# A change to a kernel

A Trainium2 kernel in raw Bass. Each change is traced through the code before it is run; then its result is given, and at the end why.

## The inputs

From the reference program:

~~~python
kernel_name = 'mk_perceiver_d1_seqx_r8_4116b9'
~~~

The reference program's inputs, by name, type and shape:

~~~text
x: float32 [4, 128, 128]
ctx_1024: float32 [4, 2048, 128]
mask_BxS2_bf1: bool [4, 2048]
L0_xattn_ln1_s: float32 [128]
L0_xattn_ln1_b: float32 [128]
L0_xattn_lnc_s: float32 [128]
L0_xattn_lnc_b: float32 [128]
L0_xattn_Wq: float32 [128, 1024]
L0_xattn_Wkv: float32 [128, 2048]
L0_xattn_null_kv: float32 [2, 64]
L0_xattn_Wo: float32 [1024, 128]
L0_xattn_lno_s: float32 [128]
L0_xattn_lno_b: float32 [128]
L0_attn_Wq: float32 [128, 128]
L0_attn_bq: float32 [128]
L0_attn_Wk: float32 [128, 128]
L0_attn_bk: float32 [128]
L0_attn_Wv: float32 [128, 128]
L0_attn_bv: float32 [128]
L0_attn_Wo: float32 [128, 128]
L0_attn_norm_w: float32 [8]
L0_ffn_ln_g: float32 [128]
L0_ffn_ln_b: float32 [128]
L0_ffn_attn_w: float32 [128, 128]
L0_ffn_attn_b: float32 [128]
L0_ffn_gate_w: float32 [128, 8]
L0_ffn_w1: float32 [8, 128, 512]
L0_ffn_b1: float32 [8, 512]
L0_ffn_w2: float32 [8, 512, 128]
L0_ffn_b2: float32 [8, 128]
L0_ffn_next_w: float32 [128, 128]
L0_ffn_next_b: float32 [128]
~~~

## The kernel

This version passes the check below. Parts that the changes do not touch are left out, as marked.

~~~python
from contextlib import ExitStack
import numpy as np
import concourse.bass as bass
from concourse import mybir
ALU = mybir.AluOpType
ACT = mybir.ActivationFunctionType
AX_X = mybir.AxisListType.X
F32 = mybir.dt.float32
F16 = mybir.dt.float16
U8 = mybir.dt.uint8
P = 128
B = 4
NCTX = 2048
JT = NCTX // P
NT = B * JT
H, DH = 16, 64
HT = H * DH // P
NHEADS = B * H
# ... lines 19 to 26 left out
WSCALE = 64.0
W = B * P
(V_LN1S, V_LN1B, V_LNCS, V_LNCB, V_G, V_B, V_AB, V_NK, V_NV, V_B1) = range(10)
# ... lines 30 to 34 left out
def build(nc, x, ctx_in, mask, Wq, Wkv, Wo, w1, w2, vectors, spread, squares, rope, out):
    with ExitStack() as ctx:
# ... lines 37 to 39 left out
        def S(name):
            if name not in sems:
                sems[name] = ctx.enter_context(nc.semaphore(name))
            return sems[name]
        cx = sb("cx", [P, NT, P])
        cs = sb("cs", [P, 3, 4, JT, P], F16)
        qh = sb("qh", [P, NHEADS * P], F16)
# ... lines 47 to 50 left out
        ring = sb("ring", [P, 6144])
        pT = ring[:, :].bitcast(F16).rearrange("p (s w t q) -> p s w t q", s=3, w=2, t=JT)
        absorb = sb("absorb", [P, H, P])
        wvo = sb("wvo", [P, H, P + 1])
        xnT = sb("xnT", [P, W])
        osb = sb("osb", [P, 2, P])
# ... lines 57 to 79 stand in the diff
        mrow8 = sb("mrow8", [NT, P], U8)
        mcol = sb("mcol", [P, NT])
        mless = sb("mless", [P, NT])
        ident = sb("ident", [P, P])
# ... lines 84 to 87 left out
        awT = sb("awT", [P, 4 * P])
# ... lines 89 to 99 left out
        nullm = sb("nullm", [P, H])
        nk4 = sb("nk4", [P, 1])
        nvb = sb("nvb", [P, P])
        c0 = sb("c0", [P, P])
# ... lines 104 to 119 left out
        nneg = sb("nneg", [P, NHEADS])
# ... lines 121 to 126 left out
        ps = ctx.enter_context(nc.psum_tensor("ps", [P, 8, 512], F32))
        psf = ps[:, :, :].rearrange("p a n -> p (a n)")
        REGION = [psf[:, 1024 * r:1024 * (r + 1)] for r in range(3)]
        PAIR4 = psf[:, 2048:3072]
        PAIR6 = psf[:, 3072:4096]
        SC = REGION[0:2]
        absf = absorb[:, :, :].rearrange("p h d -> p (h d)")
        qhf, qlf = qh[:, :].bitcast(F32), ql[:, :].bitcast(F32)
        def four(flat):
            return flat.rearrange("p (b n) -> p b n", b=B)
# ... lines 137 to 143 stand in the diff
        stT = ring[:, 2048:4096].bitcast(F16).rearrange("p (b s g n) -> p b s g n", b=B, s=2, g=4)
        patt = [ring[:, at:at + 1024] for at in (4096, 5120, 0, 1024)]
        hb = pw[:, 0:2].rearrange("p a n -> p (a n)")
        hg = pw[:, 2:4].rearrange("p a n -> p (a n)")
# ... lines 148 to 154 left out
        def by_parity(banks):
            return banks.rearrange("p (o j n) -> p o j n", o=2, n=P)
        def of_head(flat, h):
            return flat.rearrange("p (b h n) -> p h b n", b=B, h=H)[:, h]
        def o_bank(h):
            return 6 + h % 2
# ... lines 161 to 168 stand in the diff
        def _(sp):
            sp.dma_start(vrow, vectors).then_inc(S("vec_in"), 16)
            sp.dma_start(mrow8[:, :], mask.rearrange("b (t p) -> (b t) p", p=P)).then_inc(S("mask_in"), 16)
            sp.dma_start(cx[:, 0:JT // 2, :],
# ... lines 173 to 175 left out
            sp.dma_start(aw_in, squares[M_AW:M_NEXT].rearrange("k p n -> p k n")).then_inc(S("aw_in"), 16)
            sp.dma_start(rowb[:, :], spread.partition_broadcast(P)).then_inc(S("row_in"), 16)
# ... lines 178 to 180 left out
            def rotate(b, lo):
                if b == 0 and lo == 0:
                    sp.wait_ge(S("c0_hi_act"), 1)
                    sp.wait_ge(S("c0_hi_dve"), 1)
                elif b == 0:
                    sp.wait_ge(S("c0_lo"), 1)
                elif lo == 0:
                    sp.wait_ge(S("c_cast"), b)
                    sp.wait_ge(S("c_hi"), b)
                else:
                    sp.wait_ge(S("c_lo"), b)
                sp.dma_start_transpose(
# ... lines 193 to 220 stand in the diff
            sp.dma_start(rp[:, :], rope).then_inc(S("late_in"), 16)
# ... lines 222 to 232 stand in the diff
            sp.wait_ge(S("stored"), 16)
        @block.gpsimd
        def _(gp):
            n = [0]
            def step(ins):
                n[0] += 1
                ins.then_inc(S("gp_step"), 1)
                gp.wait_ge(S("gp_step"), n[0])
# ... lines 241 to 248 left out
            G.memset(wvo[:, :, P:P + 1], 0.0).then_inc(S("wvo_zero"), 1)
            gp.wait_ge(S("wvo_zero"), 1)
            G.memset(wvo[0:1, :, P:P + 1], 1.0).then_inc(S("wvo_pick"), 1)
            step(G.memset(mhalf[:, :], -0.5))
            G.tensor_copy(ident16[:, :], ident[:, :]).then_inc(S("ident16"), 1)
            gp.wait_ge(S("wo_in"), 16)
            step(G.tensor_tensor(wo_sum[:, :, :], wo[:, 0:4, :], wo[:, 4:8, :], ALU.add))
# ... lines 256 to 263 stand in the diff
                    unit = 2 * i + half
                    keys = slice(half * UK, (half + 1) * UK)
                    gp.wait_ge(S("ph_ready"), unit + 1)
                    G.tensor_tensor(pl[:, i % 2, keys], pw[:, unit % 4, :], ph[:, i % 2, keys],
                                    ALU.subtract).then_inc(S("pl_ready"), 1)
            def ln_columns(b):
                scale, shift = ln_col[:, b, 0, :], ln_col[:, b, 1, :]
                gp.wait_ge(S("ln_stats"), b)
# ... lines 272 to 275 left out
                G.tensor_scalar(shift, shift, -1.0, 0.0, op0=ALU.mult, op1=ALU.add).then_inc(S("ln_cols"), 1)
            def rsqrt(name, s_, dst, src, scale, e, w):
                gp.wait_ge(S(name + "_var"), s_ + 1)
# ... lines 279 to 282 left out
            def cross_part(s_):
                gp.wait_ge(S("rope_ready"), 1)
                gp.wait_ge(S("qkv_ready"), s_ + 1)
                c3 = cross.rearrange("p (m d) -> p m d", d=D2)
                q3 = qk[:, s_ * 512:(s_ + 1) * 512].rearrange("p (m d) -> p m d", d=D2)
                for k in range(2):
                    G.tensor_tensor(c3[:, :, k::2], q3[:, :, 1 - k::2],
                                    sinw[:, k::2].unsqueeze(1).to_broadcast([P, DH, 4]), ALU.mult).then_inc(S("cross"), 1)
            def causal_cut(hb_):
                gp.wait_ge(S("squared"), hb_ + 1)
                pv = patt[hb_ % 4].rearrange("p (h q) -> p h q", h=8)
                G.affine_select(out=pv, in_=pv, compare_op=ALU.is_ge, fill=0.0, base=0,
# ... lines 295 to 312 stand in the diff
            causal_cut(0)
            causal_cut(1)
            cross_part(1)
            causal_cut(2)
# ... lines 317 to 320 left out
        def _(act):
            act.dma_start(x_sb[:, :, :], x.rearrange("b t d -> t b d")).then_inc(S("x_in"), 16)
            act.dma_start(wq, Wq).then_inc(S("wq_in"), 16)
            act.dma_start(wkv, Wkv).then_inc(S("wkv_in"), 16)
            act.dma_start(wo, Wo.rearrange("(t p) n -> p t n", p=P)).then_inc(S("wo_in"), 16)
            def root(name, dst, src, e, scale=1.0):
                act.wait_ge(S(name + "_var"), 1)
                A.activation(dst, src, ACT.Sqrt, bias=eps[:, e:e + 1], scale=scale).then_inc(S(name + "_sd"), 1)
            root("x", sd2[:, :], mv2[:, :, 1], 3, 1.0 + 1e-6)
            act.wait_ge(S("wqT_mm"), 1)
            A.activation(wqT, PAIR4.rearrange("p (t n) -> p t n", t=HT), ACT.Copy).then_inc(S("wqT_ready"), 1)
            act.wait_ge(S("xnT_mm"), 1)
            A.activation(xnT[:, :], ps[:, 6, :], ACT.Identity, bias=col[:, V_LN1B:V_LN1B + 1],
# ... lines 334 to 339 stand in the diff
                last = A.activation(cx[:, t, :], cx[:, t, :], ACT.Identity, bias=nmr[:, t:t + 1], scale=rmask[:, t:t + 1])
# ... lines 341 to 357 stand in the diff
                    unit = 2 * i + half
                    if unit >= 4:
                        act.wait_ge(S("pl_ready"), unit - 3)
                    A.activation(pw[:, unit % 4, :], REGION[unit % 3], ACT.Exp,
                                 bias=negm[:, i:i + 1]).then_inc(S("p32_ready"), 1)
                for half in range(2):
                    unit = 2 * i + half
                    act.wait_ge(S("p32_ready"), unit + 1)
                    if i >= 2 and half == 0:
                        act.wait_ge(S(f"phT{i % 2}"), 16 * (i // 2))
                    A.activation(ph[:, i % 2, half * UK:(half + 1) * UK], pw[:, unit % 4, :], ACT.Copy).then_inc(S("ph_ready"), 1)
            def null_exps(g):
                act.wait_ge(S("null_arg"), 4 * g + 4)
                A.activation(pnull[:, 4 * g:4 * g + 4], pnull[:, 4 * g:4 * g + 4], ACT.Exp).then_inc(S("pnull"), 1)
# ... lines 372 to 393 stand in the diff
            def root_rms(s_):
                act.wait_ge(S("rms_var"), s_ + 1)
                v = rms[:, s_ * DH:(s_ + 1) * DH]
                A.activation(v, v, ACT.Sqrt, bias=eps[:, 2:3], scale=1.0 / D2).then_inc(S("rms_sd"), 1)
            def second_copies(s_):
                act.wait_ge(S("st_hi"), s_ + 1)
                b2 = slice(2 * s_, 2 * s_ + 2)
                A.activation(st[:, b2, 0, :, 2 * D2:3 * D2], st[:, b2, 0, :, 0:D2], ACT.Copy).then_inc(S("st_copy"), 1)
                A.activation(st[:, b2, 1, :, D2:2 * D2], st[:, b2, 1, :, 0:D2], ACT.Copy).then_inc(S("st_copy"), 1)
            def parts_T(b):
                act.wait_ge(S("stT_mm"), b + 1)
                A.activation(stT[:, b].rearrange("p s g n -> p (s g n)"), ps[:, ST_BANK[b], :].bitcast(F16),
                             ACT.Copy).then_inc(S(f"stT{b}"), 1)
            def values(s_):
# ... lines 408 to 411 left out
                for k in range(4):
                    A.activation(vz5[:, 2 * s_:2 * s_ + 2, :, k * (32 + D2):k * (32 + D2) + D2],
                                 v5[:, 2 * s_:2 * s_ + 2, :, k, :], ACT.Copy).then_inc(S("vz_ready"), 1)
            def square_pattern(hb_):
                act.wait_ge(S("s2_mm"), hb_ + 1)
                if hb_ >= 4:
                    act.wait_ge(S("z_mm"), hb_ - 3)
                A.activation(patt[hb_ % 4], SC[hb_ % 2], ACT.Square, scale=wm[:, 2:3]).then_inc(S("squared"), 1)
            for i in range(NHEADS):
# ... lines 421 to 442 stand in the diff
            parts_T(0)
            parts_T(1)
            act.wait_ge(S("wm_ready"), 1)
# ... lines 446 to 456 left out
            A.activation(sd3[:, :], mv2[:, :, 1], ACT.Sqrt, bias=eps[:, 4:5], scale=1.0 + 1e-5).then_inc(S("wh_sd"), 1)
            root("x2", sd2[:, :], mv2[:, :, 1], 0)
            for c in range(4):
                act.wait_ge(S("hb_ready"), c + 1)
                for dst in (hgh, hg):
                    A.activation(dst[:, c * 512:(c + 1) * 512], hb[:, c * 512:(c + 1) * 512], ACT.Gelu).then_inc(S("hg_ready"), 1)
            act.wait_ge(S("fo_ready"), 1)
            A.activation(fg, fo, ACT.Gelu).then_inc(S("fg_ready"), 1)
        @block.vector
        def _(dve):
            n = [0]
            def step(ins):
                n[0] += 1
                ins.then_inc(S("dve_step"), 1)
            def settle():
                dve.wait_ge(S("dve_step"), n[0])
            def done(ins, name, c=1):
                ins.then_inc(S(name), 1)
                dve.wait_ge(S(name), c)
# ... lines 476 to 487 left out
            def normalise(dst, src, r, ready, tiles=range(B)):
                for t in tiles:
                    V.tensor_scalar(dst[:, t, :], src[:, t, :], mv2[:, t, 0:1], r[:, t:t + 1],
                                    op0=ALU.subtract, op1=ALU.mult).then_inc(S(ready), 1)
# ... lines 492 to 506 left out
            V.tensor_scalar(lmat[:, 1:P], dmat[:, 1:P], V_col(col, V_LNCS), None, op0=ALU.mult).then_inc(S("lmat"), 1)
            dve.wait_ge(S("mask_mm"), 1)
            V.tensor_copy(mcol[:, :], ps[:, 7, 0:NT]).then_inc(S("mask_col"), 1)
            one_over(rs2, sd2, "x")
            normalise(xn, x_sb, rs2, "xn_ready")
            dve.wait_ge(S("mask_col"), 1)
# ... lines 513 to 528 stand in the diff
            step(V.tensor_tensor(rmask[:, :], rs[:, :], mcol[:, 0:JT], ALU.mult))
            settle()
            step(V.scalar_tensor_tensor(out=nmr[:, :], in0=mv[:, :, 0], scalar=-1.0, in1=rmask[:, :], op0=ALU.mult, op1=ALU.mult))
            settle()
            dve.sem_inc(S("c_scale"), 1)
            first8, last8 = slice(0, JT // 2), slice(JT // 2, JT)
            for t in range(JT // 2, JT):
                step(V.tensor_scalar(cx[:, t, :], cx[:, t, :], mv[:, t, 0:1], rmask[:, t:t + 1], op0=ALU.subtract, op1=ALU.mult))
            settle()
            step(V.tensor_copy(c_of(0, 0)[:, last8, 1:P], cx[:, last8, 1:P]))
# ... lines 539 to 559 stand in the diff
                                       in1=of_head(qh[:, :], h), op0=ALU.add, op1=ALU.subtract).then_inc(S("ql_ready"), 1)
            def query_both(h, bank):
                dve.wait_ge(S("g_mm"), h + 1)
                V.tensor_scalar(of_head(qh[:, :], h), four(ps[:, bank, :]), qbias[:, 0:1], None,
# ... lines 564 to 574 stand in the diff
                for t in range(t0, t1):
                    step(V.bn_stats(stats_b[:, t, :], cx[:, b * JT + t, :]))
            def ln_moments(b):
                settle()
# ... lines 579 to 581 left out
                dve.sem_inc(S("ln_stats"), 1)
            def lo_tiles(b, part):
# ... lines 584 to 586 left out
                t0 = 8 * part
                V.tensor_tensor(c_of(b, 1)[:, t0:t0 + 8, :], cx[:, b * JT + t0:b * JT + t0 + 8, :],
                                c_of(b, 0)[:, t0:t0 + 8, :], ALU.subtract).then_inc(S("c_sub"), 1)
                if part == 1:
                    dve.wait_ge(S("c_sub"), 2 * b)
                    V.memset(c_of(b, 1)[:, :, 0:1], 0.0).then_inc(S("c_lo"), 1)
# ... lines 593 to 603 stand in the diff
                    unit = 2 * i + half
                    dve.wait_ge(S("s_mm"), unit + 1)
                    V.tensor_reduce(mx[:, i % 2, half:half + 1], REGION[unit % 3], op=ALU.max, axis=AX_X,
# ... lines 607 to 610 left out
            def null_arg(i):
                dve.wait_ge(S("m_ready"), i + 1)
                V.tensor_scalar(pnull[:, i:i + 1], negm[:, i:i + 1], nneg[:, i:i + 1], None,
                                op0=ALU.subtract).then_inc(S("null_arg"), 1)
            def sum_out(h):
# ... lines 616 to 618 left out
                V.tensor_copy(osb[:, h % 2, :], ps[:, o_bank(h), 0:P]).then_inc(S("o_out"), 1)
            def add_head(h):
# ... lines 621 to 629 left out
                V.scalar_tensor_tensor(out=y3[:, b, :], in0=zh[:, 0:P], scalar=rden[:, h:h + 1],
                                       in1=y3[:, b, :] if h % H else c0[:, :], op0=ALU.mult,
                                       op1=ALU.add).then_inc(S("y_acc"), 1)
            def two(s_):
                return range(2 * s_, 2 * s_ + 2)
            def out_norm(s_):
                dve.wait_ge(S("y_acc"), 2 * H * (s_ + 1))
# ... lines 637 to 654 left out
            def tokens_out(s_, bank):
                dve.wait_ge(S("uT_mm"), s_ + 1)
                V.tensor_copy(uT[:, s_ * 2 * P:(s_ + 1) * 2 * P], ps[:, bank, 0:2 * P]).then_inc(S("uT_ready"), 1)
# ... lines 658 to 674 left out
            def projected(s_, bank):
                q = qk[:, s_ * 512:(s_ + 1) * 512]
                dve.wait_ge(S("qkv_mm"), s_ + 1)
                done(V.tensor_tensor(q.rearrange("p (b n) -> p b n", b=2), ps[:, bank, :].rearrange("p (b n) -> p b n", b=2),
                                     bqkv[:, 0:2 * P].unsqueeze(1).to_broadcast([P, 2, 2 * P]), ALU.add), "qkv_ready", s_ + 1)
            def values_out(s_, part):
                dve.wait_ge(S("val_mm"), s_ + 1)
                V.tensor_tensor(val[:, s_ * 2 * P:(s_ + 1) * 2 * P].rearrange("p (b n) -> p b n", b=2),
                                part.rearrange("p (b n) -> p b n", b=2),
                                bqkv[:, 2 * P:3 * P].unsqueeze(1).to_broadcast([P, 2, P]), ALU.add).then_inc(S("val_ready"), 1)
            def rope_cos(s_):
                q = qk[:, s_ * 512:(s_ + 1) * 512]
                step(V.tensor_tensor(rotated(s_), q.rearrange("p (m d) -> p m d", d=D2),
                                     cosw[:, :].unsqueeze(1).to_broadcast([P, DH, D2]), ALU.mult))
            def rope_squares(s_):
                dve.wait_ge(S("qk_squared"), s_ + 1)
                V.tensor_reduce(rms[:, s_ * DH:(s_ + 1) * DH], qk_sq.rearrange("p (m d) -> p m d", d=D2), op=ALU.add,
                                axis=AX_X).then_inc(S("rms_var"), 1)
            def rope_cross(s_):
                rr = rotated(s_)
                dve.wait_ge(S("cross"), 2 * s_ + 2)
                settle()
                step(V.tensor_tensor(rr, rr, cross.rearrange("p (m d) -> p m d", d=D2), ALU.add))
# ... lines 698 to 705 left out
            def rope_parts(s_):
                dve.wait_ge(S("st_clear"), 1)
                b2 = slice(2 * s_, 2 * s_ + 2)
                r5 = qk_r.rearrange("p (b s h d) -> p b s h d", b=B, s=2, h=H2)[:, b2]
                s5 = st[:, b2]
# ... lines 711 to 737 stand in the diff
                    den_column(i // H + (i > 2))
                if i == 26:
                    dve.wait_ge(S("row_in"), 16)
                    step(V.tensor_tensor(xb[:, :, :], x_sb[:, :, :], lnob.unsqueeze(1).to_broadcast([P, B, P]), ALU.add))
                elif i == 27:
                    rope_tables()
                elif i == 37:
# ... lines 745 to 780 stand in the diff
            add_head(60)
            sum_out(61)
            add_head(61)
# ... lines 784 to 806 left out
            for hb_ in (4, 6):
                dve.wait_ge(S("squared"), hb_ + 1)
                pv = patt[hb_ % 4].rearrange("p (h q) -> p h q", h=8)
                V.tensor_tensor(pv, pv, causal[:, :].unsqueeze(1).to_broadcast([P, 8, P]), ALU.mult).then_inc(S("cut_dve"), 1)
# ... lines 811 to 825 left out
            V.tensor_tensor(xal, xaT, xah, ALU.subtract).then_inc(S("xal_ready"), 1)
            def gelu_lo(c):
                dve.wait_ge(S("hg_ready"), 2 * c + 2)
                V.tensor_tensor(hgl[:, c * 512:(c + 1) * 512], hg[:, c * 512:(c + 1) * 512],
                                hgh[:, c * 512:(c + 1) * 512], ALU.subtract).then_inc(S("hgl_ready"), 1)
            for c in range(4):
                dve.wait_ge(S("h_mm"), c + 1)
                b1c = col[:, V_B1 + 8 * c:V_B1 + 8 * (c + 1)].unsqueeze(2).to_broadcast([P, 8, 2 * TE])
                V.scalar_tensor_tensor(out=hb[:, c * 512:(c + 1) * 512].rearrange("p (a n) -> p a n", a=8),
                                       in0=ps[:, 3 + c, :].rearrange("p (a n) -> p a n", a=8), scalar=1.0 / WSCALE,
                                       in1=b1c, op0=ALU.mult, op1=ALU.add).then_inc(S("hb_ready"), 1)
# ... lines 837 to 851 left out
            V.tensor_tensor(fin, fg, x2, ALU.add).then_inc(S("fin"), 1)
        @block.tensor
        def _(pe):
            def mm(o, a, b_, start=True, stop=True, **k):
                return T.matmul(o, a, b_, start=start, stop=stop, **k)
            pe.wait_ge(S("consts"), 1)
            pe.wait_ge(S("vec_in"), 16)
            T.transpose(ps[:, 6, 0:NVEC], vrow, ident[0:NVEC, 0:NVEC]).then_inc(S("vec_mm"), 1)
            pe.wait_ge(S("mask_f32"), 1)
            T.transpose(ps[:, 7, 0:NT], mrow, ident[0:NT, 0:NT]).then_inc(S("mask_mm"), 1)
# ... lines 862 to 871 left out
            for t in range(HT):
                last = mm(SC[0][:, t * P:(t + 1) * P], wkv[:, t * P:(t + 1) * P], lmat[:, :])
            last.then_inc(S("wkT_mm"), 1)
# ... lines 875 to 923 stand in the diff
                if i % H == 0:
                    pe.wait_ge(S("cTh_in"), 16 * (b + 1))
                    pe.wait_ge(S("cTl_in"), 16 * (b + 1))
                q = slice(i * P, (i + 1) * P)
# ... lines 928 to 935 stand in the diff
                        for c in range(2):
                            keys = half * UK + c * 512
                            last = mm(REGION[unit % 3][:, c * 512:(c + 1) * 512], a[:, q], cT[:, keys:keys + 512],
                                      start=kk == 0, stop=kk == 2)
                    last.then_inc(S("s_mm"), 1)
            def average(h):
# ... lines 942 to 948 left out
                for t in range(JT):
                    mm(out_, c_of(b, 0)[:, t, :], pT[:, s, 0, t, :], start=t == 0, stop=False)
                    mm(out_, c_of(b, 1)[:, t, :], pT[:, s, 0, t, :], start=False, stop=False)
                pe.wait_ge(S(f"plT{h % 2}"), 16 * (h // 2 + 1))
                for t in range(JT):
                    last = mm(out_, c_of(b, 0)[:, t, :], pT[:, s, 1, t, :], start=False, stop=t == JT - 1)
# ... lines 955 to 960 stand in the diff
                    pe.wait_ge(S("u_ready"), 2 * s_ + b + 1)
                    last = T.transpose(ps[:, bank, b * P:(b + 1) * P], u[:, 2 * s_ + b, :], ident[:, :])
                last.then_inc(S("uT_mm"), 1)
# ... lines 964 to 967 left out
                last.then_inc(S("qkv_mm"), 1)
            def project_values(s_, part):
                for b in range(2):
# ... lines 971 to 1005 stand in the diff
                to_output(h - 1)
                average(h)
            to_output(NHEADS - 1)
# ... lines 1009 to 1028 left out
            def weighted(hb_):
                b, half = hb_ // 2, hb_ % 2
# ... lines 1031 to 1084 left out
            mm(ps[:, 2, :], attnw, wnT, start=False).then_inc(S("xaT_mm"), 1)
            pe.wait_ge(S("xah_ready"), 1)
            pe.wait_ge(S("xal_ready"), 1)
            pe.wait_ge(S("w_lo"), 8)
# ... lines 1089 to 1110 left out
def V_col(col, i):
    return col[:, i:i + 1]
# ... lines 1113 to 1145 left out
~~~

## The check

Each version is built for the chip and then run in the instruction-level simulator with its race detector on. The run must end, and the outputs must be finite and agree with the reference within bounds. A version can fail by a data race, a semaphore race, a deadlock, NaN or inf, wrong values, a read of memory that it has not written, or a refusal by the build. The simulator fills memory that was never written with NaN and refuses most reads of bytes that still belong to an earlier tile. The race detector takes semaphore waits and drains, with what follows from them, as order. Queue order serves between TensorE's matmuls and transposes, except in the row-tile case below; on another engine it does not order a compute instruction's write after an earlier compute instruction's read, whatever the distance. It also counts as data races, when nothing orders them, two engines on one PSUM bank and 32-partition quadrant, reads included; two matmuls from different row tiles of one tiling mode into one bank and quadrant; and two Pool instructions in which different Q7 cores both read or both write the same 16 partitions, the cores being counted from each operand's start partition. A wait on an engine's compute instruction covers its earlier compute instructions. Most reads of SBUF or PSUM bytes last written under another tensor's name are refused, padding included.

## Change 1, to the kernel above

~~~diff
--- before.py
+++ after.py
@@ -57,23 +57,24 @@
         y3 = sb("y3", [P, B, P])
         def c_of(b, which):
             return cs[:, b % 3, which]
-        wkv = ring[:, 0:2048]
-        wq = ring[:, 2048:3072]
-        wo = ring[:, 3072:4096].rearrange("p (t n) -> p t n", t=HT)
-        wkT = ring[:, 4096:5120].rearrange("p (t d) -> p t d", t=HT)
-        wvT = ring[:, 5120:6144].rearrange("p (t d) -> p t d", t=HT)
+        slot1, slot2 = (cs[:, k].rearrange("p w t d -> p (w t d)").bitcast(F32) for k in (1, 2))
+        wkv = slot1[:, 0:2048]
+        aw_in = slot1[:, 2048:2560].rearrange("p (k n) -> p k n", k=4)
+        wo_sum = slot1[:, 2560:3072].rearrange("p (t n) -> p t n", t=4)
+        wq = slot2[:, 0:1024]
+        wo = slot2[:, 1024:2048].rearrange("p (t n) -> p t n", t=HT)
+        wkT = slot2[:, 2048:3072].rearrange("p (t d) -> p t d", t=HT)
+        wvT = slot2[:, 3072:4096].rearrange("p (t d) -> p t d", t=HT)
         wqT = pw[:, 0, :].rearrange("p (t n) -> p t n", t=HT)
         xn = pw[:, 1, 0:512].rearrange("p (b n) -> p b n", b=B)
         vrow = pw[0:NVEC, 1, 512:640]
         mrow = pw[0:NT, 1, 640:768]
         plf = pl[:, :, :].rearrange("p s n -> p (s n)").bitcast(F32)
         phf = ph[:, :, :].rearrange("p s n -> p (s n)").bitcast(F32)
-        aw_in = plf[:, 1024:1536].rearrange("p (k n) -> p k n", k=4)
-        wo_sum = plf[:, 1536:2048].rearrange("p (t n) -> p t n", t=4)
         cxf = cx[:, :, :].rearrange("p t d -> p (t d)")
         w_flat = [cxf[:, 2048 * k:2048 * (k + 1)].bitcast(F16) for k in range(4)]
         w1h, w1l, w2h, w2l = (w.rearrange("p (e t n) -> p e t n", e=E, t=FT) for w in w_flat)
-        stage = cs[:, 1].rearrange("p w t d -> p (w t d)").bitcast(F32).rearrange("p (k n) -> p k n", k=2)
+        stage = slot1.rearrange("p (k n) -> p k n", k=4)
         x_sb = sb("x_sb", [P, B, P])
         xb = x_sb
         col = sb("col", [P, NVEC])
@@ -137,7 +138,6 @@
         yh, x1, u, x1u = (four(absf[:, 512 * k:512 * (k + 1)]) for k in range(4))
         uT, qk, cross = qhf[:, 0:512], qhf[:, 512:1536], qhf[:, 1536:2048]
         qk_r, qk_sq, val = qlf[:, 0:1024], qlf[:, 1024:1536], qlf[:, 1536:2048]
-        slot2 = cs[:, 2].rearrange("p w t d -> p (w t d)").bitcast(F32)
         vz = slot2[:, 0:2048]
         st_flat = slot2[:, 2048:4096]
         st = st_flat.bitcast(F16).rearrange("p (b s h c) -> p b s h c", b=B, s=2, h=H2)
@@ -161,8 +161,8 @@
         def spare_bank(i):
             return 6 + (i + 1) % 2
         def split_of(k):
-            half = slice(2048 * (k % 2), 2048 * (k % 2) + 2048)
-            return w_flat[k // 2 * 2][:, half], w_flat[k // 2 * 2 + 1][:, half]
+            part = slice(1024 * (k % 4), 1024 * (k % 4) + 1024)
+            return w_flat[k // 4 * 2][:, part], w_flat[k // 4 * 2 + 1][:, part]
         block = ctx.enter_context(nc.Block())
         T, V, A, G = nc.tensor, nc.vector, nc.scalar, nc.gpsimd
         @block.sync
@@ -193,28 +193,24 @@
                     c_of(b, 2 + lo), c_of(b, lo).rearrange("p t d -> p (t d)")).then_inc(S(["cTh_in", "cTl_in"][lo]), 16)
             def turn_hi(i):
                 sp.wait_ge(S("ph_ready"), 2 * i + 2)
-                if i == 0:
-                    sp.wait_ge(S("wvT_mm"), 1)
-                elif i <= 2:
-                    sp.wait_ge(S("wo_summed"), 1)
-                    sp.wait_ge(S("wvo_mm"), 2)
-                else:
+                if i >= 3:
                     sp.wait_ge(S("o_mm"), i - 2)
                 sp.dma_start_transpose(pT[:, i % 3, 0], ph[:, i % 2, :]).then_inc(S(f"phT{i % 2}"), 16)
             def turn_lo(i):
                 sp.wait_ge(S("pl_ready"), 2 * i + 2)
                 sp.dma_start_transpose(pT[:, i % 3, 1], pl[:, i % 2, :]).then_inc(S(f"plT{i % 2}"), 16)
             def load_weights(k):
-                if k < 2:
+                if k < 4:
                     sp.wait_ge(S("o_mm"), 2 * H)
                 else:
-                    sp.wait_ge(S("w_lo"), 2 * (k - 1))
-                if k < 2:
-                    sp.dma_start(stage[:, k % 2].rearrange("p (e f) -> p e f", e=4),
-                                 w1[4 * k:4 * k + 4].rearrange("e d f -> d e f")).then_inc(S(f"w_in{k}"), 16)
+                    sp.wait_ge(S("w_lo"), k - 3)
+                e = 2 * (k % 4)
+                if k < 4:
+                    sp.dma_start(stage[:, k % 4].rearrange("p (e f) -> p e f", e=2),
+                                 w1[e:e + 2].rearrange("e d f -> d e f")).then_inc(S(f"w_in{k}"), 16)
                 else:
-                    sp.dma_start(stage[:, k % 2].rearrange("p (a n) -> p a n", n=P),
-                                 w2[4 * k - 8:4 * k - 4].rearrange("e (t p) n -> p (e t) n", p=P)).then_inc(S(f"w_in{k}"), 16)
+                    sp.dma_start(stage[:, k % 4].rearrange("p (a n) -> p a n", n=P),
+                                 w2[e:e + 2].rearrange("e (t p) n -> p (e t) n", p=P)).then_inc(S(f"w_in{k}"), 16)
             rotate(0, 0)
             rotate(0, 1)
             sp.dma_start(late_w[:, :, :], squares[M_NEXT:M_ATTN + 1].rearrange("k p n -> p k n")).then_inc(S("late_in"), 16)
@@ -222,11 +218,12 @@
             for i in range(NHEADS):
                 turn_hi(i)
                 turn_lo(i)
-                if i in (13, 29, 45):
+                if i in (11, 25, 41):
                     rotate(i // H + 1, 0)
+                elif i in (13, 28, 44):
                     rotate(i // H + 1, 1)
-                if i in (36, 37, 50, 54):
-                    load_weights({36: 0, 37: 1, 50: 2, 54: 3}[i])
+                elif i in (35, 37, 47, 49, 51, 53, 55, 57):
+                    load_weights((35, 37, 47, 49, 51, 53, 55, 57).index(i))
             o3 = out.rearrange("b t d -> t b d")
             sp.wait_ge(S("fin"), 1)
             sp.dma_start(o3, fin).then_inc(S("stored"), 16)
@@ -256,8 +253,6 @@
             step(G.tensor_tensor(wo_sum[:, 0:2, :], wo_sum[:, 0:2, :], wo_sum[:, 2:4, :], ALU.add))
             G.tensor_tensor(wo_sum[:, 0, :], wo_sum[:, 0, :], wo_sum[:, 1, :], ALU.add).then_inc(S("wo_summed"), 1)
             def low_parts(i):
-                if i == 1:
-                    gp.wait_ge(S("c0_mm"), 1)
                 if i >= 2:
                     gp.wait_ge(S(f"plT{i % 2}"), 16 * (i // 2))
                 for half in range(2):
@@ -295,18 +290,18 @@
                                 pattern=[[0, 8], [1, P]], channel_multiplier=-1).then_inc(S("cut_gp"), 1)
             for i in range(NHEADS):
                 low_parts(i)
-                if i in (3, 19, 35):
+                if i in (2, 17, 33):
                     ln_columns(i // H + 1)
                 elif i == 38:
                     norm_rs("y", 0, 1e-6)
-                elif i == 41:
+                elif i == 42:
                     norm_rs("x1", 0, 1e-5)
-                elif i == 48:
+                elif i == 51:
                     cross_part(0)
-                elif i == 52:
+                elif i == 55:
                     gp.wait_ge(S("o_mm"), 3 * H)
                     G.memset(vz, 0.0).then_inc(S("vz_clear"), 1)
-                elif i == 53:
+                elif i == 56:
                     G.memset(st_flat, 0.0).then_inc(S("st_clear"), 1)
             norm_rs("y", 1, 1e-6)
             norm_rs("x1", 1, 1e-5)
@@ -334,6 +329,16 @@
                          scale=col[:, V_LN1S:V_LN1S + 1]).then_inc(S("xnT_ready"), 1)
             act.wait_ge(S("wkT_mm"), 1)
             A.activation(wkT.rearrange("p t d -> p (t d)"), SC[0], ACT.Copy, scale=QSCALE).then_inc(S("wkT_raw"), 1)
+            act.wait_ge(S("wvT_mm"), 1)
+            A.activation(wvT.rearrange("p t d -> p (t d)"), SC[1], ACT.Copy).then_inc(S("wvT_raw"), 1)
+            act.wait_ge(S("c0_mm"), 1)
+            A.activation(c0[:, :], ps[:, 6, 0:P], ACT.Copy).then_inc(S("c0_ready"), 1)
+            A.activation(awT[:, :], ps[:, 7, :], ACT.Copy).then_inc(S("c0_ready"), 1)
+            act.wait_ge(S("absorb_mm"), 1)
+            even = by_parity(psf[:, 2048:4096])[:, 0]
+            A.activation(absorb[:, :, :].rearrange("p (j o) d -> p o j d", o=2)[:, 0, :, 1:P], even[:, :, 1:P],
+                         ACT.Copy).then_inc(S("absorb_even"), 1)
+            A.activation(nullm[:, :].rearrange("p (j o) -> p o j", o=2)[:, 0], even[:, :, 0], ACT.Copy).then_inc(S("absorb_even"), 1)
             root("c", sd[:, :], mv[:, :, 1], 1)
             act.wait_ge(S("c_scale"), 1)
             for t in range(JT // 2):
@@ -341,17 +346,18 @@
             last.then_inc(S("c0_normed"), 1)
             act.wait_ge(S("c0_normed"), 1)
             A.activation(c_of(0, 0)[:, 0:JT // 2, 1:P], cx[:, 0:JT // 2, 1:P], ACT.Copy).then_inc(S("c0_hi_act"), 1)
-            act.wait_ge(S("wvT_mm"), 1)
-            A.activation(wvT.rearrange("p t d -> p (t d)"), SC[1], ACT.Copy).then_inc(S("wvT_raw"), 1)
-            act.wait_ge(S("absorb_mm"), 1)
-            even = by_parity(psf[:, 2048:4096])[:, 0]
-            A.activation(absorb[:, :, :].rearrange("p (j o) d -> p o j d", o=2)[:, 0, :, 1:P], even[:, :, 1:P],
-                         ACT.Copy).then_inc(S("absorb_even"), 1)
-            A.activation(nullm[:, :].rearrange("p (j o) -> p o j", o=2)[:, 0], even[:, :, 0], ACT.Copy).then_inc(S("absorb_even"), 1)
-            for h in range(4):
+            def query_hi(h):
                 act.wait_ge(S("g_mm"), h + 1)
                 A.activation(of_head(qh[:, :], h), four(ps[:, o_bank(h), :]), ACT.Identity,
                              bias=qbias[:, 0:1]).then_inc(S("qh_ready"), 1)
+            def value_output(k, banks):
+                act.wait_ge(S("wvo_mm"), k + 1)
+                A.activation(wvo[:, k * 8:(k + 1) * 8, 0:P].rearrange("p (j o) n -> p o j n", o=2),
+                             by_parity(banks), ACT.Copy).then_inc(S("wvo_ready"), 1)
+            query_hi(0)
+            query_hi(1)
+            value_output(0, PAIR4)
+            value_output(1, PAIR6)
             def exps(i):
                 act.wait_ge(S("m_ready"), i + 1)
                 for half in range(2):
@@ -372,22 +378,21 @@
             def norm_tiles(b, t0):
                 if t0 == 0:
                     act.wait_ge(S("ln_cols"), b)
-                for t in range(t0, t0 + 2):
+                for t in range(t0, min(t0 + 3, JT)):
                     at = b * JT + t
                     last = A.activation(cx[:, at, :], cx[:, at, :], ACT.Identity, bias=ln_col[:, b, 1, t:t + 1],
                                         scale=ln_col[:, b, 0, t:t + 1])
                 last.then_inc(S("c_normed"), 1)
             def hi_tiles(b):
-                act.wait_ge(S("c_normed"), 8 * b)
+                act.wait_ge(S("c_normed"), 6 * b)
                 tiles = slice(b * JT, (b + 1) * JT)
                 if b == 3:
                     act.wait_ge(S("o_mm"), H)
                 A.activation(c_of(b, 0)[:, :, 1:P], cx[:, tiles, 1:P], ACT.Copy).then_inc(S("c_cast"), 1)
                 A.activation(c_of(b, 0)[:, :, 0:1], mless[:, tiles].unsqueeze(2), ACT.Copy).then_inc(S("c_hi"), 1)
-            def weight_hi(k, half):
+            def weight_hi(k):
                 act.wait_ge(S(f"w_in{k}"), 16)
-                part = slice(half * 1024, (half + 1) * 1024)
-                A.activation(split_of(k)[0][:, part], stage[:, k % 2, part], ACT.Copy, scale=WSCALE).then_inc(S("w_hi"), 1)
+                A.activation(split_of(k)[0], stage[:, k % 4], ACT.Copy, scale=WSCALE).then_inc(S("w_hi"), 1)
             def squares_of(s_):
                 act.wait_ge(S("qkv_ready"), s_ + 1)
                 A.activation(qk_sq, qk[:, s_ * 512:(s_ + 1) * 512], ACT.Square).then_inc(S("qk_squared"), 1)
@@ -421,22 +426,16 @@
                 exps(i)
                 if i % 4 == 3:
                     null_exps(i // 4)
-                for b, first in ((1, 4), (2, 20), (3, 36)):
-                    if first <= i < first + 8:
-                        norm_tiles(b, 2 * (i - first))
-                    elif i == first + 8:
+                for b, first in ((1, 4), (2, 18), (3, 34)):
+                    if first <= i < first + 6:
+                        norm_tiles(b, 3 * (i - first))
+                    if i == first + 5:
                         hi_tiles(b)
-                if i in (46, 47):
-                    weight_hi(0, i - 46)
-                elif i in (49, 50):
-                    weight_hi(1, i - 49)
-                elif i in (53, 54):
-                    weight_hi(2, i - 53)
-                elif i in (57, 58):
-                    weight_hi(3, i - 57)
-                elif i == 48:
+                if i in (46, 47, 49, 50, 54, 56, 58, 60):
+                    weight_hi((46, 47, 49, 50, 54, 56, 58, 60).index(i))
+                elif i == 52:
                     squares_of(0)
-                elif i == 59:
+                elif i == 61:
                     values(0)
             root_rms(0)
             second_copies(0)
@@ -513,16 +512,22 @@
             step(V.tensor_scalar(mless[:, :], mcol[:, :], -1.0, None, op0=ALU.add))
             step(V.tensor_scalar(nk4[:, :], V_col(col, V_NK), QSCALE, None, op0=ALU.mult))
             V.tensor_scalar(nvb[:, :], ident[:, :], 0.0, V_col(col, V_NV), op0=ALU.mult, op1=ALU.add).then_inc(S("nvb"), 1)
+            step(V.memset(absorb[:, :, 0:1], 0.0))
+            settle()
+            dve.wait_ge(S("wkT_raw"), 1)
+            V.tensor_scalar(wkT[:, :, 0:1], wkT[:, :, 0:1], -1.0, nk4[:, 0:1], op0=ALU.mult, op1=ALU.add).then_inc(S("wkT_ready"), 1)
             dve.wait_ge(S("ctx_in0"), 32)
             for t in range(JT):
+                if t == JT // 2:
+                    dve.wait_ge(S("wvT_raw"), 1)
+                    V.tensor_scalar(wvT[:, :, 0:1], wvT[:, :, 0:1], V_col(col, V_NV), None,
+                                    op0=ALU.subtract).then_inc(S("wvT_ready"), 1)
                 step(V.bn_stats(stats[:, t, :], cx[:, t, :]))
             settle()
             for t in range(JT - 1):
                 step(V.bn_aggr(mv[:, t, :], stats[:, t, :]))
             settle()
             done(V.bn_aggr(mv[:, JT - 1, :], stats[:, JT - 1, :]), "c_var")
-            dve.wait_ge(S("wkT_raw"), 1)
-            V.tensor_scalar(wkT[:, :, 0:1], wkT[:, :, 0:1], -1.0, nk4[:, 0:1], op0=ALU.mult, op1=ALU.add).then_inc(S("wkT_ready"), 1)
             dve.wait_ge(S("c_sd"), 1)
             step(V.reciprocal(rs[:, :], sd[:, :]))
             settle()
@@ -539,21 +544,17 @@
             step(V.tensor_copy(c_of(0, 0)[:, :, 0:1], mless[:, 0:JT].unsqueeze(2)))
             settle()
             dve.sem_inc(S("c0_hi_dve"), 1)
-            step(V.tensor_tensor(c_of(0, 1)[:, last8, :], cx[:, last8, :], c_of(0, 0)[:, last8, :], ALU.subtract))
-            dve.wait_ge(S("c0_hi_act"), 1)
-            step(V.tensor_tensor(c_of(0, 1)[:, first8, :], cx[:, first8, :], c_of(0, 0)[:, first8, :], ALU.subtract))
-            settle()
-            V.memset(c_of(0, 1)[:, :, 0:1], 0.0).then_inc(S("c0_lo"), 1)
-            step(V.memset(absorb[:, :, 0:1], 0.0))
             dve.wait_ge(S("absorb_mm"), 2)
             odd = by_parity(psf[:, 2048:4096])[:, 1]
             step(V.tensor_copy(absorb[:, :, :].rearrange("p (j o) d -> p o j d", o=2)[:, 1, :, 1:P], odd[:, :, 1:P]))
             step(V.tensor_copy(nullm[:, :].rearrange("p (j o) -> p o j", o=2)[:, 1], odd[:, :, 0]))
             settle()
             dve.sem_inc(S("absorb_odd"), 1)
-            dve.wait_ge(S("wvT_raw"), 1)
-            V.tensor_scalar(wvT[:, :, 0:1], wvT[:, :, 0:1], V_col(col, V_NV), None,
-                            op0=ALU.subtract).then_inc(S("wvT_ready"), 1)
+            step(V.tensor_tensor(c_of(0, 1)[:, last8, :], cx[:, last8, :], c_of(0, 0)[:, last8, :], ALU.subtract))
+            dve.wait_ge(S("c0_hi_act"), 1)
+            step(V.tensor_tensor(c_of(0, 1)[:, first8, :], cx[:, first8, :], c_of(0, 0)[:, first8, :], ALU.subtract))
+            settle()
+            V.memset(c_of(0, 1)[:, :, 0:1], 0.0).then_inc(S("c0_lo"), 1)
             def query_lo(h, bank):
                 dve.wait_ge(S("qh_ready"), h + 1)
                 V.scalar_tensor_tensor(out=of_head(ql[:, :], h), in0=four(ps[:, bank, :]), scalar=qbias[:, 0:1],
@@ -564,11 +565,9 @@
                                 op0=ALU.add).then_inc(S("qh_ready"), 1)
                 query_lo(h, bank)
             query_lo(0, o_bank(0))
+            dve.wait_ge(S("null_mm"), 1)
+            done(V.tensor_scalar(nneg[:, :], ps[:, 0, 0:NHEADS], -1.0, None, op0=ALU.mult), "nulls")
             query_lo(1, o_bank(1))
-            dve.wait_ge(S("null_mm"), 1)
-            done(V.tensor_scalar(nneg[:, :], ps[:, 5, 0:NHEADS], -1.0, None, op0=ALU.mult), "nulls")
-            query_lo(2, o_bank(2))
-            query_lo(3, o_bank(3))
             def ln_stats(b, t0, t1):
                 if t0 == 0:
                     dve.wait_ge(S(f"ctx_in{b}"), 16)
@@ -593,11 +592,10 @@
             def den_column(b):
                 dve.wait_ge(S("cTh_in"), 16 * (b + 1))
                 V.tensor_copy(c_of(b, 0)[:, :, 0:1], mcol[:, b * JT:(b + 1) * JT].unsqueeze(2)).then_inc(S("c_den"), 1)
-            def weight_lo(k, half):
-                dve.wait_ge(S("w_hi"), 2 * k + half + 1)
+            def weight_lo(k):
+                dve.wait_ge(S("w_hi"), k + 1)
                 hi, lo = split_of(k)
-                part = slice(half * 1024, (half + 1) * 1024)
-                V.scalar_tensor_tensor(out=lo[:, part], in0=stage[:, k % 2, part], scalar=WSCALE, in1=hi[:, part],
+                V.scalar_tensor_tensor(out=lo, in0=stage[:, k % 4], scalar=WSCALE, in1=hi,
                                        op0=ALU.mult, op1=ALU.subtract).then_inc(S("w_lo"), 1)
             def head_max(i):
                 for half in range(2):
@@ -711,27 +709,17 @@
                 done(V.tensor_copy(st.rearrange("p b s h c -> p (b s h) c")[:, s_ * DH:(s_ + 1) * DH, 0:D2], rotated(s_)), "st_hi", s_ + 1)
                 V.tensor_tensor(s5[:, :, 0, :, D2:2 * D2], r5[:, :, 0], s5[:, :, 0, :, 0:D2], ALU.subtract).then_inc(S("st_lo"), 1)
                 V.tensor_tensor(s5[:, :, 1, :, 2 * D2:3 * D2], r5[:, :, 1], s5[:, :, 1, :, 0:D2], ALU.subtract).then_inc(S("st_lo"), 1)
-            def opening_part(i):
-                if i < 2:
-                    dve.wait_ge(S("wvo_mm"), i + 1)
-                    V.tensor_copy(wvo[:, i * 8:(i + 1) * 8, 0:P].rearrange("p (j o) n -> p o j n", o=2),
-                                  by_parity(PAIR6)).then_inc(S("wvo_ready"), 1)
-                else:
-                    dve.wait_ge(S("c0_mm"), 1)
-                    V.tensor_copy(c0[:, :], ps[:, 6, 0:P]).then_inc(S("c0_ready"), 1)
-                    V.tensor_copy(awT[:, :], ps[:, 7, :]).then_inc(S("c0_ready"), 1)
-                ln_stats(1, 6 * i, min(6 * i + 6, JT))
             def between(i):
                 if i < 3:
-                    opening_part(i)
+                    ln_stats(1, 6 * i, min(6 * i + 6, JT))
                 if i == 2:
                     ln_moments(1)
-                for b, first in ((2, 14), (3, 30)):
+                for b, first in ((2, 12), (3, 28)):
                     if first <= i < first + 4:
                         ln_stats(b, 4 * (i - first), 4 * (i - first) + 4)
                     elif i == first + 4:
                         ln_moments(b)
-                for b, first in ((1, 12), (2, 28), (3, 44)):
+                for b, first in ((1, 11), (2, 25), (3, 41)):
                     if first <= i < first + 2:
                         lo_tiles(b, i - first)
                 if i in (2, 15, 31, 47):
@@ -745,36 +733,35 @@
                     out_norm(0)
                 elif i == 40:
                     residual(0)
-                elif i == 43:
+                elif i == 45:
                     next_norm(0)
                     keep_sum(0)
+                elif i == 50:
+                    rope_cos(0)
+                elif i == 54:
+                    rope_squares(0)
+                    rope_cross(0)
+                if i in (48, 49, 51, 52, 56, 58, 60, 62):
+                    weight_lo((48, 49, 51, 52, 56, 58, 60, 62).index(i))
+            for i in range(NHEADS):
+                if i == 3:
+                    query_both(6, o_bank(6))
+                    query_both(7, o_bank(7))
+                elif 4 <= i < 12:
+                    query_both(i + 4, spare_bank(i))
                 elif i == 47:
-                    rope_cos(0)
+                    tokens_out(0, spare_bank(i))
+                elif i == 48:
+                    projected(0, spare_bank(i))
                 elif i == 49:
-                    rope_squares(0)
-                elif i == 50:
-                    rope_cross(0)
-                if i in (47, 48):
-                    weight_lo(0, i - 47)
-                elif i in (51, 52):
-                    weight_lo(1, i - 51)
-                elif i in (55, 56):
-                    weight_lo(2, i - 55)
-                elif i in (59, 60):
-                    weight_lo(3, i - 59)
-            for i in range(NHEADS):
-                if 3 <= i < H - 1:
-                    query_both(i + 1, spare_bank(i))
-                elif i == 44:
-                    tokens_out(0, spare_bank(i))
-                elif i == 45:
-                    projected(0, spare_bank(i))
-                elif i == 46:
                     values_out(0, ps[:, spare_bank(i), 0:2 * P])
                 head_max(i)
                 if i >= 4:
                     add_head(i - 4)
                 null_arg(i)
+                if 1 <= i < 3:
+                    query_both(2 * i, o_bank(2 * i))
+                    query_both(2 * i + 1, o_bank(2 * i + 1))
                 between(i)
                 if i >= 3:
                     sum_out(i - 3)
@@ -875,49 +862,45 @@
             for t in range(HT):
                 last = mm(SC[1][:, t * P:(t + 1) * P], wkv[:, (HT + t) * P:(HT + t + 1) * P], lmat[:, :])
             last.then_inc(S("wvT_mm"), 1)
+            pe.wait_ge(S("nvb"), 1)
+            pe.wait_ge(S("wo_summed"), 1)
+            pe.wait_ge(S("aw_in"), 16)
+            pe.wait_ge(S("xnT_ready"), 1)
+            pe.wait_ge(S("mask_col"), 1)
+            mm(ps[:, 6, 0:P], nvb[:, :], wo_sum[:, 0, :])
+            for k in range(4):
+                last = T.transpose(ps[:, 7, k * P:(k + 1) * P], aw_in[:, k, :], ident[:, :])
+            last.then_inc(S("c0_mm"), 1)
             pe.wait_ge(S("wqT_ready"), 1)
             pe.wait_ge(S("wkT_ready"), 1)
-            pe.wait_ge(S("xnT_ready"), 1)
-            pe.wait_ge(S("mask_col"), 1)
+            pe.wait_ge(S("c0_ready"), 2)
             for odd in range(2):
                 r = slice(odd * DH, (odd + 1) * DH)
                 for h in range(odd, H, 2):
                     last = mm(by_parity(psf[:, 2048:4096])[:, odd, h // 2, :], wqT[r, h // 2, :], wkT[r, h // 2, :])
                 last.then_inc(S("absorb_mm"), 1)
-            pe.wait_ge(S("absorb_even"), 2)
-            pe.wait_ge(S("absorb_odd"), 1)
             def query(h, bank):
+                if h >= 2:
+                    pe.wait_ge(S("ql_ready"), h - 1)
                 mm(ps[:, bank, :], absorb[:, h, :], xnT[:, :]).then_inc(S("g_mm"), 1)
-            query(0, o_bank(0))
-            query(1, o_bank(1))
-            for b in range(B):
-                last = mm(ps[:, 5, b * H:(b + 1) * H], xnT[:, b * P:(b + 1) * P], nullm[:, :])
-            last.then_inc(S("null_mm"), 1)
-            for h in (2, 3):
-                pe.wait_ge(S("ql_ready"), h - 1)
-                query(h, o_bank(h))
-            def value_output(k):
+            def value_output(k, banks):
                 if k == 0:
-                    pe.wait_ge(S("ql_ready"), 4)
                     pe.wait_ge(S("wvT_ready"), 1)
                     pe.wait_ge(S("wo_in"), 16)
-                else:
-                    pe.wait_ge(S("wvo_ready"), 1)
                 for odd in range(2):
                     r = slice(odd * DH, (odd + 1) * DH)
                     for h in range(odd, 8, 2):
                         t = (k * 8 + h) // 2
-                        last = mm(by_parity(PAIR6)[:, odd, h // 2, :], wvT[r, t, :], wo[r, t, :])
+                        last = mm(by_parity(banks)[:, odd, h // 2, :], wvT[r, t, :], wo[r, t, :])
                 last.then_inc(S("wvo_mm"), 1)
-            def constants():
-                pe.wait_ge(S("wvo_ready"), 2)
-                pe.wait_ge(S("nvb"), 1)
-                pe.wait_ge(S("wo_summed"), 1)
-                mm(ps[:, 6, 0:P], nvb[:, :], wo_sum[:, 0, :])
-                pe.wait_ge(S("aw_in"), 16)
-                for k in range(4):
-                    last = T.transpose(ps[:, 7, k * P:(k + 1) * P], aw_in[:, k, :], ident[:, :])
-                last.then_inc(S("c0_mm"), 1)
+            pe.wait_ge(S("absorb_even"), 2)
+            query(0, o_bank(0))
+            pe.wait_ge(S("absorb_odd"), 1)
+            for b in range(B):
+                last = mm(ps[:, 0, b * H:(b + 1) * H], xnT[:, b * P:(b + 1) * P], nullm[:, :])
+            last.then_inc(S("null_mm"), 1)
+            query(1, o_bank(1))
+            value_output(0, PAIR4)
             def scores(i):
                 b = i // H
                 pe.wait_ge(S("ql_ready"), i + 1 if i < H else H)
@@ -928,8 +911,10 @@
                 hT, lT = (c_of(b, 2 + k).rearrange("p t d -> p (t d)") for k in range(2))
                 for half in range(2):
                     unit = 2 * i + half
+                    if unit == 0:
+                        pe.wait_ge(S("nulls"), 1)
                     if unit == 2:
-                        pe.wait_ge(S("nulls"), 1)
+                        pe.wait_ge(S("wvo_ready"), 1)
                     if unit >= 3:
                         pe.wait_ge(S("p32_ready"), unit - 2)
                     for kk, (a, cT) in enumerate(((qh, hT), (ql, hT), (qh, lT))):
@@ -955,6 +940,8 @@
                 last.then_inc(S("o_mm"), 1)
             def to_output(h):
                 pe.wait_ge(S("o_out"), h + 1)
+                if h == 0:
+                    pe.wait_ge(S("wvo_ready"), 2)
                 mm(ps[:, o_bank(h), P:2 * P + 1], osb[:, h % 2, :], wvo[:, h % H, :]).then_inc(S("zh_mm"), 1)
             def tokens_T(s_, bank):
                 for b in range(2):
@@ -971,35 +958,40 @@
                     last = mm(part[:, b * P:(b + 1) * P], uT[:, (2 * s_ + b) * P:(2 * s_ + b + 1) * P], awT[:, 2 * P:3 * P])
                 last.then_inc(S("val_mm"), 1)
             for i in range(NHEADS):
-                if 3 <= i < H - 1:
-                    if i == 3:
-                        pe.wait_ge(S("c0_ready"), 2)
+                if i == 3:
+                    query(6, o_bank(6))
+                    query(7, o_bank(7))
+                elif 4 <= i < 12:
                     if i >= 5:
                         pe.wait_ge(S("y_acc"), i - 4)
-                    query(i + 1, spare_bank(i))
-                elif 44 <= i <= 46:
+                    query(i + 4, spare_bank(i))
+                elif 47 <= i <= 49:
                     pe.wait_ge(S("y_acc"), i - 4)
-                    if i == 44:
+                    if i == 47:
                         tokens_T(0, spare_bank(i))
-                    elif i == 45:
+                    elif i == 48:
                         project(0, spare_bank(i))
                     else:
                         project_values(0, ps[:, spare_bank(i), 0:2 * P])
                 scores(i)
                 if i >= 4:
                     to_output(i - 4)
-                if i < 2:
-                    value_output(i)
-                elif i == 2:
-                    constants()
+                if i == 0:
+                    pe.wait_ge(S("ql_ready"), 2)
+                    value_output(1, PAIR6)
+                elif i < 3:
+                    if i == 1:
+                        pe.wait_ge(S("wvo_ready"), 2)
+                    query(2 * i, o_bank(2 * i))
+                    query(2 * i + 1, o_bank(2 * i + 1))
                 else:
-                    if i < H - 1:
-                        pe.wait_ge(S("ql_ready"), i + 2)
-                    elif i == 44:
+                    if i < 12:
+                        pe.wait_ge(S("ql_ready"), i + 5)
+                    elif i == 47:
                         pe.wait_ge(S("uT_ready"), 1)
-                    elif i == 45:
+                    elif i == 48:
                         pe.wait_ge(S("qkv_ready"), 1)
-                    elif i == 46:
+                    elif i == 49:
                         pe.wait_ge(S("val_ready"), 1)
                     average(i - 3)
             for h in range(NHEADS - 3, NHEADS):
~~~

### Trace

1. Hunks in order.
- Buffers: `wkv`, `aw_in`, `wo_sum` move into `slot1`; `wq`, `wo`, `wkT`, `wvT` into `slot2`; `stage` becomes four parts of 1024 words.
- `split_of` works in 1024-column parts, k = 0..7.
- SP: `turn_hi` loses the weight waits; there are eight `load_weights`; rotations are at 11/13, 25/28, 41/44.
- Pool: the `c0_mm` wait in `low_parts` goes; trips shift.
- ACT: `wvT`, `c0`, `awT` and the even absorb copies come before `root("c")`; `query_hi(0..1)` and `value_output` follow; `norm_tiles` goes by threes; the `weight_hi` schedule changes.
- DVE: `absorb` memset and `wkT` fix come early, the odd absorb copy precedes the low parts, `nneg` reads bank 0, queries 2..15 are re-timed, `weight_lo` is re-timed.
- PE: constants come first, then absorb products, then `query(0)`, null products, `query(1)`, `value_output(0, PAIR4)`; the loop order changes.

2. Slots. One slot is 4*16*128 = 8192 fp16 = 4096 words. slot1: 0:2048, 2048:2560, 2560:3072. slot2: 0:1024, 1024:2048, 2048:3072, 3072:4096. All fit, with no overlap. Does batch 1 overwrite `wkv` while it is being read? `hi_tiles(1)` runs on ACT after `act.wait_ge(S("wvT_mm"), 1)`. `aw_in` and `wo_sum` are overwritten by the transpose that waits on `c_cast`, which follows ACT's `c0_mm` wait. `wo` and `wvT` are last read by the second value product, and ACT waits on `wvo_mm` 2. These orders hold.

3. Removed waits in `turn_hi`. They protected `ring` while it held the weights. Ring now holds only pT until the late tensors, so slots 0..2 are free on the first three turns. For i = 3 the wait `o_mm` >= 1 frees slot 0.

4. Opening constants. PE waits on `xnT_ready` (bank 6) and `mask_col` (bank 7) before `mm(ps[:, 6, 0:P], ...)` and the four transposes into bank 7. ACT copies both and raises `c0_ready` twice. The absorb products wait on `c0_ready` 2 and `wqT_ready` (banks 4 and 5). DVE reads `c0` in `add_head(0)` with no printed wait on `c0_ready`; if its wait is on `zh_mm` then `to_output(0)`, behind PE's `c0_ready` wait, orders it, though that line is left out.

5. Absorb products and their copies. `by_parity(psf[:, 2048:4096])` splits 2048 columns with o=2, so index 0 covers columns 2048:3072 (banks 4 and 5) and index 1 covers 3072:4096 (banks 6 and 7). ACT copies index 0 and raises `absorb_even` twice. DVE copies index 1:
`odd = by_parity(psf[:, 2048:4096])[:, 1]`, after `dve.wait_ge(S("absorb_mm"), 2)`, then raises `absorb_odd`.

6. The first query. PE now runs
`pe.wait_ge(S("absorb_even"), 2)`, `query(0, o_bank(0))`, `pe.wait_ge(S("absorb_odd"), 1)`.
`o_bank(0)` is 6 + 0 = 6, so `mm(ps[:, bank, :], absorb[:, 0, :], xnT)` writes all of bank 6. Does anything hold it until DVE has read bank 6? Inside `query`, the `ql_ready` wait applies only for h >= 2. `absorb_even` comes from ACT, which read banks 4 and 5 only. PE's last earlier wait covering DVE work is `wkT_ready`, raised before `bn_stats`. None of these follows the odd read.

7. Direction of the timing. The odd copy on DVE comes after `dve.wait_ge(S("c_sd"), 1)`. `c_sd` comes from ACT's `root("c")`, which now stands after both `absorb_even` copies. So PE is released before DVE reaches the odd copy, which still has the statistics scaling and eight tile normalisations ahead of it. The matmul goes into bank 6 while the products of odd heads 1, 3, 5 and 7 are still unread there (index 1, j = 0..3). DVE then reads bank 6 unordered with that write. The Trainium skill's PSUM page gives bank × quadrant as the unit that needs a semaphore between engines; here even the same bytes are touched.

8. Could the operand itself be at fault? Head 0 is even, so `absorb[:, 0, 1:P]` is ACT's. Column 0 is DVE's memset, settled before `wkT_ready`, on which PE waited. The source is ordered; only the destination is not.

9. Null products and `query(1)`. These follow `absorb_odd`. Bank 0 was read by ACT for `wkT` before `wkT_raw`, which DVE and PE follow. `scores(0)` waits on `nulls` before overwriting bank 0. Value products go to banks 4 and 5 after `absorb_even`; unit 2 waits on `wvo_ready` 1.

10. Loop banks. i=0: `ql_ready` 2 frees banks 6 and 7 for `value_output(1, PAIR6)`; ACT copies it before `exps(0)`, and `scores(0)` needs no exps, so no cycle forms. i=1 waits on `wvo_ready` 2, then queries 2 and 3. i=3 queries 6 and 7 wait on `ql_ready` 5 and 6; `ql_ready` 8 then precedes `average(0)`. i=5: `y_acc` 1 frees bank 6 for query 9. i=11: query 15 in bank 6, then `ql_ready` 16. Trips 47, 48 and 49 use banks 6, 7, 6 with `y_acc` 43, 44, 45, which cover heads 42, 43, 44.

11. Weights. Load 0 at i=35 waits on `o_mm` 32, so batch 1 has left slot1. Load 4 at 51 waits on `w_lo` 1 (DVE trip 48); load 7 at 57 waits on `w_lo` 4 (trip 52). `weight_hi(7)` is at 60 and `weight_lo(7)` at 62, for a total of 8, as PE expects. No cycle is visible. `vz` waits on `o_mm` 48 before its memset at trip 55.

12. Weighing. The one fault is step 6: `query(0)` writes bank 6 with no order against DVE's read of the odd products. By step 7 it is met on every schedule, during the opening. The lost products for odd heads would also spoil values, but the unordered access is met first. A data race is expected.

Verdict before the run: it fails with a data race (chance of passing: 3 in 100).

### Result

The version failed with a data race.

~~~text
PsumBankConflict: PSUM bank conflict (core 0): DVE READ(ps) and the earlier PE WRITE(ps) both use PSUM bank 6, partitions 0-31, and nothing orders them: the earlier instruction is PE instruction #52 and engine DVE is only synchronized with PE instructions through #51.
Prior Instruction I-3499 :  PE Matmult wait:S[absorb_even]>=2 out=[dt.float32@ps_set+3072:[[4096, 128], [1, 512]]] in=[dt.float32@xnT_set:[[512, 128], [1, 512]], dt.float32@absorb_set:[[2048, 128], [1, 128]]] start_tensor_calc=True stop_tensor_calc=True tile_size=(128, 128) tile_position=(0, 0)  update:S[g_mm]++1
Current Instruction I-1797 : DVE TensorCopy wait:S[absorb_mm]>=2 out=[dt.float32@absorb_set+129:[[2048, 128], [256, 8], [1, 127]]] in=[dt.float32@ps_set+3073:[[4096, 128], [128, 8], [1, 127]]]  update:S[dve_step]++1
~~~

## Trying a fix

Step 6 found this. PE instruction #52 is `query(0, o_bank(0))`, writing bank 6 (offset 3072 = 6 * 512) behind `absorb_even` only. DVE's I-1797 reads offset 3073 of `ps`, knowing PE through #51. The repair puts `absorb_odd` before that matmul.

~~~diff
--- before.py
+++ after.py
@@ -895,6 +895,6 @@
                 last.then_inc(S("wvo_mm"), 1)
             pe.wait_ge(S("absorb_even"), 2)
+            pe.wait_ge(S("absorb_odd"), 1)
             query(0, o_bank(0))
-            pe.wait_ge(S("absorb_odd"), 1)
             for b in range(B):
                 last = mm(ps[:, 0, b * H:(b + 1) * H], xnT[:, b * P:(b + 1) * P], nullm[:, :])
~~~

`absorb_odd` is raised after DVE has settled both odd reads, so `query(0)` and `query(1)` find banks 6 and 7 free. The wait adds no cycle: DVE reaches the odd copies through `absorb_mm`, `c_sd` and `c_scale` work, none of which needs `g_mm`, and ACT asks for `g_mm` only after its opening copies. The counts stay the same. The remaining risk is a hidden race over the moved weights or the re-timed trips, where some lines are left out. Chance of passing: 85 in 100.

The patched version passed the check.

The run confirms that `absorb_odd` before `query(0, o_bank(0))` orders bank 6, and that no later fault stops this version in the simulator; it was not run on a chip. This is a cure. It gives up the overlap of query 0 with DVE's odd copies and keeps the rest of the change. The odd copies, with the `absorb_odd` increment, could also be placed before `dve.wait_ge(S("c_sd"), 1)`, but that alone orders nothing: PE would still need the wait ahead of `query(0, o_bank(0))`. That placement is untried.

## Why change 1 failed

The rule is the PSUM page's: two engines on one bank × quadrant need an order between them. Before the change PE waited for both `absorb_even` and `absorb_odd` ahead of the first query, so both readers had left the product banks. The count from one reader says nothing of the other where, as here, nothing makes the first wait for the other.

A chip could be harmed: the matmul can overwrite the products of heads 1, 3, 5 and 7 before DVE copies them, and an overlap in time would raise the collision error (not run).

The trace in hindsight. The trace's forecast of a data race was right. Steps 6 and 7 decided it and hold: bank 6 had no wait for DVE's read, and the message has PE's write first. Step 4 rests partly on a left-out line, the wait in `add_head`, and says so. The patched version leaves those lines alone and passed, so that doubt about `c0` is not borne out. Steps 10 and 11 found no second fault, and the passing run shows none in the simulator.

To carry over. When a wait for one engine's half of a shared PSUM read is moved behind a matmul, check which banks and 32-partition quadrants that engine has still to read, and whether the matmul writes any of them.
